# A change to a kernel

A Trainium2 kernel in raw Bass. Each change is traced through the code before it is run; then its result is given, and at the end why.

## The inputs

From the reference program:

~~~python
kernel_name = 'mk_flamingo_gated_d4_seqx_r8_d970b9'
~~~

The reference program's inputs, by name, type and shape:

~~~text
x: float32 [4, 256, 256]
ctx_512: float32 [4, 256, 64]
g_xattn: float32 [4]
g_ffn: float32 [4]
L0_xattn_Wq: float32 [64, 64]
L0_xattn_Wk: float32 [64, 64]
L0_xattn_gamma_raw: float32 []
L0_ffn_gate_w: float32 [16, 256]
L0_ffn_w13: float32 [16, 352, 256]
L0_ffn_w2: float32 [16, 256, 176]
L0_ffn_sw13: float32 [704, 256]
L0_ffn_sw2: float32 [256, 352]
L1_xattn_Wq: float32 [2048, 256]
L1_xattn_w_kc_q: float32 [16, 128, 192]
L1_xattn_w_kc_kv: float32 [16, 128, 64]
L1_xattn_W_qr: float32 [16, 192, 64]
L1_xattn_W_kr: float32 [16, 64, 64]
L1_xattn_Wo: float32 [256, 2048]
L1_ffn_w1: float32 [704, 256]
L1_ffn_w2: float32 [704, 256]
L1_ffn_w3: float32 [256, 704]
L2_xattn_Wc: float32 [256, 256]
L2_xattn_bc: float32 [256]
L2_ffn_W_base: float32 [256, 256]
L2_ffn_b_base: float32 [256]
L2_ffn_W_router: float32 [8, 256]
L2_ffn_A_w: float32 [8, 8, 256]
L2_ffn_B_w: float32 [8, 256, 8]
L3_xattn_Wq: float32 [256, 256]
L3_xattn_Wkv_expand: float32 [512, 64]
L3_xattn_Wout: float32 [256, 256]
L3_ffn_Wr: float32 [256, 8]
L3_ffn_br: float32 [8]
L3_ffn_Wd: float32 [8, 256, 16]
L3_ffn_bd: float32 [8, 16]
L3_ffn_Wu: float32 [8, 16, 256]
L3_ffn_bu: float32 [8, 256]
~~~

## The kernel

This version passes the check below. Parts that the changes do not touch are left out, as marked.

~~~python
from contextlib import ExitStack
import concourse.bass as bass
from concourse import mybir
F32 = mybir.dt.float32
BF16 = mybir.dt.bfloat16
ACT = mybir.ActivationFunctionType
ALU = mybir.AluOpType
AX = mybir.AxisListType.X
P = 128
NB = 4
S = 256
D = 256
TILES = NB * S // P
# ... lines 14 to 21 left out
PART = E0 + 1
H1 = 704
CH1 = -(-H1 // P)
E2, R2 = 8, 8
E3, R3 = 8, 16
LOW = -3.0e38
BONUS = 3.0 * (1.0 - 1.0 / 625.0)
KEY_HEADS = {"grouped": 4, "causal": NH}
ROWS = 6 * 16
ALL_ROWS = ROWS + 3
FOLD_AT = 3
# ... lines 33 to 46 stand in the diff
    projected = [(0, "q", b, 0), (1, "k", b, 0)] if phase == "causal" else []
    values = [(5 - t, "v", b, t) for t in range(2)]
# ... lines 49 to 54 stand in the diff
        return [(h % 2, "s", b, h) for h in (2 * n, 2 * n + 1)] if b < NB and 0 <= n < NH // 2 else []
    order = sum(front(phase, 0), [])
    for hp in range(NH // 2 + 1):
        if stacked:
# ... lines 59 to 64 left out
    if stacked:
        order += sum(front(phase, 1), [])
    for b in range(NB):
        ahead = b + 1 < NB
# ... lines 69 to 74 stand in the diff
            if stacked:
                order += scores(b + 1, hp - 1)
            if hp and (phase == "latent" or hp % 2 == 0):
                order.append((6, "o", b, hp - 1 if phase == "latent" else hp // 2 - 1))
            if not stacked:
                order += scores(b + 1, hp)
            elif ahead and hp < NH // 2:
# ... lines 82 to 89 stand in the diff
            order.append((7, "max", b + 1, 0))
            if not stacked:
                order.append((7, "turn", b + 1, 0))
# ... lines 93 to 98 stand in the diff
    for b in range(NB):
        order += [("router", b, 0), ("combine", b, 0)]
# ... lines 101 to 109 left out
    for phase in PHASES:
        if phase in ATTENTIONS:
# ... lines 112 to 117 left out
BANK_FILLS = all_fills()
def fills_before(phase, bank):
    for n, key in enumerate(BANK_FILLS[bank]):
        if key[0] in PHASES[PHASES.index(phase):]:
            return n
    return len(BANK_FILLS[bank])
def fill(phase, bank, b, k):
    return fills_before(phase, bank) + b * FILLS[phase][bank] + k + 1
def fill_at(phase, what, b, k=0):
    for bank, keys in BANK_FILLS.items():
        if (phase, what, b, k) in keys:
            return bank, keys.index((phase, what, b, k)) + 1
    raise KeyError((phase, what, b, k))
def build(nc, a, out):
    with ExitStack() as ctx:
        def sb(name, shape, dt=F32):
            return ctx.enter_context(nc.sbuf_tensor(name, shape, dt))
        def sem(name):
            return ctx.enter_context(nc.semaphore(name))
        PS = ctx.enter_context(nc.psum_tensor("PS", [P, 8, 512], F32))
        X = sb("X", [P, TILES, D])
        XN = sb("XN", [P, 2, D])
        XT = [sb(f"XT{p}", [P, 2, S]) for p in range(2)]
# ... lines 141 to 146 left out
        ident = sb("ident", [P, P])
        identb = sb("identb", [P, P], BF16)
        ones = sb("ones", [P, P])
        gates = sb("gates", [P, 9])
        TG = sb("TG", [P, 9])
# ... lines 152 to 163 left out
        NMAX = sb("NMAX", [P, 2])
        EX = sb("EX", [P, 2, 16])
        Z = sb("Z", [P, 2])
        RZ = sb("RZ", [P, 2])
        SC = sb("SC", [P, 2, 18])
        T8 = sb("T8", [P, 2, 8])
        REP = sb("REP", [P, 2, 18])
        CM = sb("CM", [P, 2, PART])
        SU = sb("SU", [P, 2])
# ... lines 173 to 181 left out
            def cut(parts, *shape):
                n = 1
                for x in shape:
                    n *= x
                v = flat[0:parts, at[0]:at[0] + n]
                at[0] += n
                assert at[0] <= flat.shape[1]
                if len(shape) == 2:
                    return v.rearrange("p (a b) -> p a b", a=shape[0])
                if len(shape) == 3:
                    return v.rearrange("p (a b c) -> p a b c", a=shape[0], b=shape[1])
                return v
            return cut
        arena = sb("arena", [P, 8992])
# ... lines 196 to 202 left out
        cut = areas(arena, 0)
# ... lines 204 to 206 left out
        NM = cut(P, 2, NH)
        NMT = cut(NH, S)
# ... lines 209 to 214 stand in the diff
        fold_c = sb("fold_c", [P, 4, DC])
        wqk0 = sb("wqk0", [DC, 2, DC])
        qk0 = areas(W_d_flat, 0)(DC, 2, NB * S)
        mlp_w = sb("mlp_w", [P, 4 * H1 + CH1 * D])
        cut = areas(mlp_w, 0)
# ... lines 220 to 230 left out
        cut = areas(W_d_flat, 0)
# ... lines 232 to 234 left out
        cut = areas(mlp_w, 0)
        KS = [half(cut, ALL_ROWS, NH, S) for _ in range(2)]
        NM3, RM = sb("NM3", [NH, 3, S], BF16), sb("RM", [NH, S])
        cut = areas(W_g[:, :, :].rearrange("p a b -> p (a b)"), 0)
# ... lines 239 to 241 left out
        wb_2 = cut(P, 2, D)
        ra_2 = cut(P, 2, E2 + E2 * R2)
        bt_2 = cut(E2 * R2, D)
        biasb_2 = cut(1, D)
        cut = areas(W_u[:, :, :].rearrange("p a b -> p (a b)"), 0)
# ... lines 247 to 249 left out
        dr_3 = cut(P, 2, E3 * R3 + E3)
        bdr_3 = cut(1, E3 * R3 + E3)
        wu_3 = cut(E3 * R3, D)
        bu_3 = cut(E3, D)
# ... lines 254 to 258 left out
        cut = areas(mlp_w, 0)
# ... lines 260 to 263 left out
        HD = areas(arena, 0)(P, CH1, S)
        HW = sb("HW", [P, 2, P])
# ... lines 266 to 271 stand in the diff
        filled = [sem(f"bank_filled{k}") for k in range(8)]
        drained = [sem(f"bank_drained{k}") for k in range(8)]
        consts_set = sem("consts_set")
        ident_ready = sem("ident_ready")
        first_loaded = sem("first_loaded")
        fold_loaded = [sem(f"fold_loaded{n}") for n in range(2)]
        down_loaded = sem("down_loaded")
        router_loaded = sem("router_loaded")
        expert_loaded = [sem(f"expert_loaded{k}") for k in range(3)]
        rope_loaded = sem("rope_loaded")
        mlp_loaded = sem("mlp_loaded")
        late_loaded = sem("late_loaded")
# ... lines 284 to 286 left out
        gates_ready = sem("gates_ready")
        qk_filled, qk_copied = sem("qk_filled"), sem("qk_copied")
        sim_filled, sim_scaled, sg_ready = sem("sim_filled"), sem("sim_scaled"), sem("sg_ready")
        masked = sem("masked")
        graph_added = sem("graph_added")
        mv_ready, rstd_ready, xn_ready = sem("mv_ready"), sem("rstd_ready"), sem("xn_ready")
        nmax_ready, comb_ready = sem("nmax_ready"), sem("comb_ready")
        tanh_ready, h_used = sem("tanh_ready"), sem("h_used")
        kv_ready = sem("kv_ready")
        max_placed, max_split = sem("max_placed"), sem("max_split")
        parts_ready, ones_set = sem("parts_ready"), sem("ones_set")
        abs_ready, thr_ready, ternary_ready = sem("abs_ready"), sem("thr_ready"), sem("ternary_ready")
# ... lines 299 to 305 stand in the diff
                for p in range(2):
                    body(j * 2 + p, p, (j * 2 + 1) if p == 0 else (j * -2 + 2))
        def pre_no(phase, b):
            return PHASES.index(phase) * NB + b + 1
        N_FIRST = 5
        @block.sync
        def _(sp):
            xv = a["x"].rearrange("(t p) d -> p t d", p=P)
            sp.dma_start(ctxT[0:DC, :], a["ctxT"]).then_inc(first_loaded, 16)
            sp.dma_start(wqk0[:, :, :], a["wqk0"]).then_inc(first_loaded, 16)
            sp.dma_start(ident[:, :], a["ident"]).then_inc(first_loaded, 16)
            sp.dma_start(gates[:, :], a["gates"]).then_inc(first_loaded, 16)
# ... lines 318 to 359 left out
            def place_max(phase):
                for b in range(NB):
                    if phase == "latent":
                        bank, value = fill_at(phase, "max", b)
                        sp.wait_ge(drained[bank], value)
                        sp.dma_start(qT1[b % 2][DC:DC + 1, :, :], NMT).then_inc(max_placed, 16)
                        continue
                    sp.wait_ge(max_split, b + 1 + (NB if phase == "causal" else 0))
                    for part in range(3):
                        row = ROWS + part
                        sp.dma_start(QS[b % 2][row:row + 1, :, :], NM3[:, part, :]).then_inc(max_placed, 16)
            place_max("latent")
            sp.wait_ge(filled[6], fill("ternary", 6, NB - 1, 0))
            for p in range(2):
                sp.dma_start(KS[p][ROWS:ALL_ROWS, :, :], a["key_ones"]).then_inc(ones_set, 16)
            place_max("grouped")
# ... lines 376 to 382 stand in the diff
        @block.gpsimd
        def _(pool):
            def rstd(n, first=False):
                pool.wait_ge(mv_ready, n + 1)
                if not first:
                    pool.wait_ge(xn_ready, n)
                pool.tensor_tensor(RS[:, :], MV[:, :, 1], eps[:, :], ALU.add).then_inc(g_step, 1)
                pool.wait_ge(g_step, n + 1)
                pool.tensor_tensor(RS[:, :], RS[:, :], neg_half[:, :], ALU.pow).then_inc(rstd_ready, 1)
# ... lines 392 to 395 left out
            BASE = NB
            def prepare(phase):
                def body(b, p, nb):
                    rstd(pre_no(phase, b) + BASE)
                return body
# ... lines 401 to 432 left out
            for k, (w, c) in enumerate(((w12[:, 0:2, :], 0), (w12[:, 2:4, :], 1), (w3[:, 0:5, :], 2),
# ... lines 434 to 441 left out
                pool.wait_ge(ternary_ready, 3 * k + 2)
# ... lines 443 to 455 stand in the diff
            act.activation(TG[:, 0:8], gates[:, 0:8], ACT.Tanh)
            act.activation(TG[:, 8:9], gates[:, 8:9], ACT.Tanh, scale=0.5).then_inc(gates_ready, 1)
            act.activation(identb[:, :], ident[:, :], ACT.Copy).then_inc(ident_ready, 1)
            for k in range(2):
                act.wait_ge(qk_filled, k + 1)
                act.activation(qk0[:, k, :], PS[0:DC, 4 + 2 * k:6 + 2 * k, :].rearrange("p a b -> p (a b)"),
                               ACT.Copy).then_inc(qk_copied, 1)
# ... lines 463 to 471 left out
            def evacuate(phase, what, b, k, *copies):
                bank, value = fill_at(phase, what, b, k)
                act.wait_ge(filled[bank], value)
                for dst, src in copies:
                    last = act.activation(dst, src, ACT.Copy)
                last.then_inc(drained[bank], 1)
# ... lines 478 to 486 left out
            def xt_out(value, p):
                act.wait_ge(filled[7], value)
                act.activation(XT[p][:, :, :], PS[:, 7, :].rearrange("p (c s) -> p c s", c=2), ACT.Copy) \
                    .then_inc(drained[7], 1)
# ... lines 491 to 556 left out
            def ternary(b, p, nb):
                for k in range(CH1):
# ... lines 559 to 562 left out
                    else:
                        act.wait_ge(drained[(k + 1) % 3], fill("ternary", (k + 1) % 3, b, -1))
# ... lines 565 to 568 left out
            def values_out(phase, b):
                for t in range(2):
                    evacuate(phase, "v", b, t, (VB[b % 2][:, t, :], PS[:, 5 - t, :]))
            def stacks_out(phase, b, n):
                for bank, what, _, _ in stacks(phase, b, n):
# ... lines 574 to 579 stand in the diff
                    stacks_out(phase, 0, n)
                xt_out(fill_at(phase, "turn", 0)[1], 1)
                values_out(phase, 1)
                n = 512 if phase == "grouped" else 384
                for b in range(NB):
                    ahead = b < NB - 1
# ... lines 586 to 591 stand in the diff
                            act.wait_ge(filled[6], fill_at(phase, "o", b, g - 1)[1])
                        for e in range(2):
                            bank, value = fill_at(phase, "st", b, 2 * hp + e)
                            act.wait_ge(filled[bank], value)
                            act.activation(probs[:, s, e, 0:n], PS[:, bank, 0:n], ACT.Exp, scale=0.25) \
                                .then_inc(drained[bank], 1)
                        if ahead:
# ... lines 599 to 633 stand in the diff
            parts = [0]
            def part():
                k = parts[0] % 4
                parts[0] += 1
                dve.memset(carrier[:, k:k + 1], 0.0)
            def start(at_):
                done[0], done[1] = at_, 0
            def link(ins):
                ins.then_inc(v_step, 1)
                done[1] += 1
                dve.wait_ge(v_step, done[0] + done[1])
            def loop(name, body, count):
                base = v_total[0]
                def one(b, p, nb):
                    start(base + b * count)
                    body(b, p, nb)
                    assert done[1] == count, (name, done[1])
                pairs(dve, one)
                v_total[0] = base + NB * count
                start(v_total[0])
            v_total = [0]
            def stats(b):
                link(dve.bn_stats(BN[:, 0, :], X[:, b * 2, :]))
                link(dve.bn_stats(BN[:, 1, :], X[:, b * 2 + 1, :]))
                part()
                dve.bn_aggr(MV[:, 0, :], BN[:, 0, :])
                dve.bn_aggr(MV[:, 1, :], BN[:, 1, :]).then_inc(mv_ready, 1)
            def normalise(n, b, used):
                dve.wait_ge(rstd_ready, n + 1)
                if used is not None:
                    dve.wait_ge(filled[7], used)
                for i in range(2):
                    last = dve.tensor_scalar(XN[:, i, :], X[:, b * 2 + i, :], MV[:, i, 0:1], RS[:, i:i + 1],
                                             ALU.subtract, ALU.mult)
                last.then_inc(xn_ready, 1)
            def prepare_stats(phase, b, nb):
                stats(nb)
            def prepare_norm(phase, b, nb):
                normalise(pre_no(phase, b) + NB, nb, fill(phase, 7, b, -1))
            def add_residual(phase, b, k, gate):
                dve.wait_ge(filled[6], fill(phase, 6, b, k))
                xb = X[:, bass.ds(b * 2, 2), :]
                dve.scalar_tensor_tensor(xb, PS[:, 6, :].rearrange("p (a d) -> p a d", a=2), gate, xb,
                                         ALU.mult, ALU.add).then_inc(drained[6], 1)
                dve.wait_ge(drained[6], fill(phase, 6, b, k))
# ... lines 679 to 825 left out
            def sequence():
                start(v_total[0])
            def sequence_end():
                v_total[0] = done[0] + done[1]
                start(v_total[0])
            def prepare_next(phase, b, counted=False):
                nb = (b + 1) % NB
                if not counted:
# ... lines 834 to 840 stand in the diff
                xb = X[:, 2 * b:2 * b + 2, :]
                dve.scalar_tensor_tensor(xb, PS[:, bank, :].rearrange("p (a d) -> p a d", a=2), gate, xb,
                                         ALU.mult, ALU.add).then_inc(drained[bank], 1)
                dve.wait_ge(drained[bank], value)
            def maximum(phase, b, h):
# ... lines 846 to 849 left out
                if phase == "causal":
                    dve.tensor_reduce(NM[:, 0, h:h + 1], PS[:, bank, 0:P], AX, ALU.max, negate=True)
                    dve.tensor_reduce(NM[:, 1, h:h + 1], PS[:, bank, S:2 * S], AX, ALU.max,
                                      negate=True).then_inc(drained[bank], 1)
# ... lines 854 to 877 left out
            def ternary(b, p, nb):
# ... lines 879 to 920 left out
            def over_denominator(phase, b, g):
                bank, value = fill_at(phase, "den", b, g)
                dve.wait_ge(filled[bank], value)
# ... lines 924 to 929 stand in the diff
                prepare_next(phase, 0)
                for h in range(NH):
                    maximum(phase, 0, h)
                split_max(phase, 0)
# ... lines 934 to 949 stand in the diff
                    if b + 2 < NB:
                        split_operands(phase, b + 2)
                    over_denominator(phase, b, 3)
# ... lines 953 to 1030 stand in the diff
            pe.wait_ge(consts_set, 1)
            for k in range(8):
# ... lines 1033 to 1046 left out
            def begin(phase, what, b, k=0):
                bank, value = fill_at(phase, what, b, k)
                pe.wait_ge(drained[bank], value - 1)
                return bank
# ... lines 1051 to 1080 left out
            def turn(n, drain, value):
                pe.wait_ge(xn_ready, n + 1)
                if drain is not None:
                    pe.wait_ge(drained[7], drain)
                for c in range(2):
                    for i in range(2):
                        last = pe.transpose(PS[:, 7, c * S + i * P:c * S + (i + 1) * P],
                                            XN[:, i, c * P:(c + 1) * P], ident[:, :])
                last.then_inc(filled[7], 1)
            def prepare(phase, b):
                k = FILLS[phase][7] - 1
                turn(pre_no(phase, b) + NB, fill(phase, 7, b, k - 1), None)
            def free(phase, k, b, n):
                pe.wait_ge(drained[k], fill(phase, k, b, n - 1))
# ... lines 1095 to 1101 left out
            for b in range(NB):
# ... lines 1103 to 1128 left out
                def down(c):
# ... lines 1130 to 1134 left out
                    for f, e, f0, m in chunks(c):
                        for i in range(2):
                            last = mm(PS[:, 6, i * D:(i + 1) * D], H[0:m, c % 2, e, i * P:(i + 1) * P],
                                      W_d[0:m, f, :], start=f == 0 and i == 0, stop=f == CH0 - 1,
                                      skip_group_check=True)
# ... lines 1140 to 1171 left out
            def turned_max(phase, b):
# ... lines 1173 to 1175 left out
                bank = begin(phase, "max", b)
                for i in range(2):
                    last = pe.transpose(PS[0:NH, bank, i * P:(i + 1) * P], NM[:, i, :], ident[:, :])
# ... lines 1179 to 1185 stand in the diff
                else:
                    pe.wait_ge(drained[7], fill_at(phase, "turn", b - 1)[1])
# ... lines 1188 to 1279 left out
            def attention(phase):
# ... lines 1281 to 1348 left out
                def values(b, hp):
# ... lines 1350 to 1352 left out
                    for e in range(2):
# ... lines 1354 to 1357 left out
                        for t in range(2):
                            q0 = P if causal and t == 1 else 0
                            last = mm(PS[32 * j:32 * j + 32, 6, q0:S], VB[b % 2][:, t, h * 32:(h + 1) * 32],
                                      probs[:, s, e, t * S:t * S + S - q0], start=t == 0, stop=t == 1,
                                      skip_group_check=True)
                    last.then_inc(probs_used if s == 0 else filled[6], 1)
                def denominators(b, g):
                    bank, value = fill_at(phase, "o", b, g)
                    pe.wait_ge(drained[bank], value)
# ... lines 1367 to 1372 stand in the diff
                    if hp:
# ... lines 1374 to 1380 left out
                operands(1, "values")
# ... lines 1382 to 1387 stand in the diff
                    for hp in range(NH // 2 + 1):
# ... lines 1389 to 1397 left out
                        if ahead and hp < NH // 2:
# ... lines 1399 to 1406 stand in the diff
                        turned_max(phase, b + 1)
# ... lines 1408 to 1412 left out
                    for g in range(4):
                        pe.wait_ge(norm_ready, (b + (NB if causal else 0)) * 4 + g + 1)
                        for i in range(2):
# ... lines 1416 to 1477 stand in the diff
    import concourse.bacc as bacc
    from concourse.bass_utils import run_bass_kernel_spmd
    f32 = np.float32
# ... lines 1481 to 1536 left out
        for block, part in enumerate(pairings[keys]):
# ... lines 1538 to 1541 left out
    for name, w in (("wo_2", g["L2_xattn_Wc"]), ("wo_3", g["L3_xattn_Wout"])):
        o = np.zeros((NH, 32, D), f32)
        o[:, :16] = w.T.reshape(NH, 16, D)
        if name == "wo_2":
# ... lines 1546 to 1552 stand in the diff
    wd = g["L3_ffn_Wd"].transpose(1, 0, 2).reshape(D, E3 * R3)
    arrays["dr_3"] = chunked(np.concatenate([wd, g["L3_ffn_Wr"]], axis=1))
    arrays["bdr_3"] = np.concatenate([g["L3_ffn_bd"].reshape(-1), g["L3_ffn_br"]]).reshape(1, -1)
# ... lines 1556 to 1572 left out
~~~

## The check

Each version is built for the chip and then run in the instruction-level simulator with its race detector on. The run must end, and the outputs must be finite and agree with the reference within bounds. A version can fail by a data race, a semaphore race, a deadlock, NaN or inf, wrong values, a read of memory that it has not written, or a refusal by the build. The simulator fills memory that was never written with NaN and refuses most reads of bytes that still belong to an earlier tile.

## Change 1, to the kernel above

~~~diff
--- before.py
+++ after.py
@@ -33,14 +33,33 @@
 ROUNDS_AT = {1: (0, 1), 2: (2, 3), 3: (4, 5), 4: (6,), 5: (7,), 6: (8,), 7: (9,)}
 GRAPH_AT = 9
 TURN_AT = 11
-PHASES = ["moe", "latent", "ternary", "grouped", "lora", "causal", "adapter"]
+PHASES = ["moe", "latent", "ternary", "grouped", "causal"]
 ATTENTIONS = ("latent", "grouped", "causal")
 FILLS = {
     "moe": {0: 7, 1: 6, 2: 7, 3: 6, 4: 7, 5: 6, 6: 1},
     "ternary": {0: 2, 1: 2, 2: 2, 6: 1, 7: 1},
-    "lora": {0: 1, 1: 1, 6: 1, 7: 1},
-    "adapter": {0: 1, 1: 1, 6: 1, 7: 1},
 }
+def job(phase, b):
+    if phase == "grouped":
+        return ("lora", b - 1, b - 1) if b else None
+    return ("adapter", b - 1, NB + b - 1) if b else ("lora", NB - 1, NB - 1)
+def normalised():
+    order = []
+    for b in range(NB):
+        order += [("graph", b), ("moe", b)]
+    order += [("latent", b) for b in range(NB)] + [("ternary", b) for b in range(NB)] + [("grouped", 0)]
+    for phase in ("grouped", "causal"):
+        order.append((phase, 1))
+        for b in range(NB + (phase == "causal")):
+            if job(phase, b):
+                order.append(job(phase, b)[:2])
+            if b + 2 < NB:
+                order.append((phase, b + 2))
+            elif b + 2 == NB and phase == "grouped":
+                order.append(("causal", 0))
+    return order
+NORMALISED = normalised()
+JOB_TURN, JOB_DOWN, JOB_CHOICE, JOB_WEIGHTS, JOB_MIXED = 1, 2, 4, 5, 6
 def front(phase, b):
     if phase == "latent":
         return [], [(i % 2, "q", b, i) for i in range(NH // 2)]
@@ -49,6 +68,8 @@
     return values, projected
 def stacks(phase, b, n):
     return [(5, "qs", b, n)] + ([(4, "ks", b, n)] if n < KEY_HEADS[phase] // 2 else [])
+def turns_next(phase, b):
+    return b + 1 < NB and not (phase == "causal" and b + 2 == NB)
 def attention_fills(phase):
     stacked = phase != "latent"
     def scores(b, n):
@@ -69,6 +90,10 @@
         if ahead and not stacked:
             order += front(phase, b + 1)[1]
         for hp in range(NH // 2 + 1):
+            if stacked and job(phase, b) and hp == JOB_TURN:
+                order.append((7, "job_turn", b, 0))
+            if stacked and job(phase, b) and hp == JOB_DOWN:
+                order.append((7, "job_down", b, 0))
             if hp < NH // 2:
                 order += [(2 + h % 2, "st", b, h) for h in (2 * hp, 2 * hp + 1)] if stacked \
                     else [(2 + 2 * (hp % 2), "st", b, hp)]
@@ -82,8 +107,12 @@
                 order += stacks(phase, b + 1, hp)
             if stacked and hp in (3, 5):
                 order.append((7, "den", b, (hp - 3) // 2))
-            if stacked and ahead and hp == 7:
+            if stacked and job(phase, b) and hp == JOB_MIXED:
+                order.append((7, "job_mixed", b, 0))
+            if stacked and turns_next(phase, b) and hp == 7:
                 order.append((7, "turn", b + 1, 0))
+        if stacked and job(phase, b):
+            order.append((7, "job_y", b, 0))
         values, projected = front(phase, b + 2) if stacked and b + 2 < NB else ([], [])
         order += values
         if ahead:
@@ -93,6 +122,8 @@
         if stacked:
             order += [(7, "den", b, 2)] + projected + [(7, "den", b, 3)]
         order.append((6 if stacked else 7, "y", b, 0))
+    if phase == "causal":
+        order += [(7, "job_" + step, NB, 0) for step in ("turn", "down", "mixed", "y")]
     return order
 def moe_fills():
     order = [("fold", 0, k) for k in range(4)] + [("graph", 0, 0), ("turn", -1, 0)]
@@ -209,6 +240,7 @@
         RD = cut(P, 2, S)
         cut = areas(arena, 0)
         VB = [cut(P, 2, 512) for _ in range(2)]
+        XJ = cut(P, 2, S)
         cut = areas(arena, 4096 + 2048)
         OTN, OTR = cut(P, 4, S), cut(P, 4, S)
         fold_b = sb("fold_b", [96, 4, 2, DC])
@@ -266,6 +298,7 @@
         HWT = sb("HWT", [P, S])
         WT = sb("WT", [E3, S])
         LG = sb("LG", [P, 2, 14])
+        LR = sb("LR", [P, 2, E3 * R3 + E3])
         ctxN = sb("ctxN", [P, TILES, DC])
         ctxNs = sb("ctxNs", [P, TILES, DC])
         r1, r2 = sb("r1", [P, 2 * DC]), sb("r2", [P, 2 * DC])
@@ -299,7 +332,7 @@
         tanh1_ready = sem("tanh1_ready")
         probs_used = sem("probs_used")
         norm_ready, divided = sem("norm_ready"), sem("divided")
-        exp_ready = sem("exp_ready")
+        exp_ready, weighted = sem("exp_ready"), sem("weighted")
         block = ctx.enter_context(nc.Block())
         def pairs(eng, body):
             with eng.Fori(0, NB // 2) as j:
@@ -376,7 +409,8 @@
             place_max("causal")
             ov = out.rearrange("(t p) d -> p t d", p=P)
             for b in range(NB):
-                sp.wait_ge(drained[6], fill("adapter", 6, b, 0))
+                bank, value = fill_at("causal", "job_y", b + 1)
+                sp.wait_ge(drained[bank], value)
                 sp.dma_start(ov[:, 2 * b:2 * b + 2, :], X[:, 2 * b:2 * b + 2, :]).then_inc(stored, 16)
             sp.wait_ge(stored, 16 * NB)
         LATE = 16 * 18
@@ -443,13 +477,8 @@
                 pool.tensor_tensor(wf, wf, less[0:parts, 0:n], ALU.subtract).then_inc(ternary_ready, 1)
                 pool.wait_ge(ternary_ready, 3 * k + 3)
             pairs(pool, prepare("ternary"))
-            for b in range(NB):
-                rstd(pre_no("grouped", b) + BASE)
-            pairs(pool, prepare("lora"))
-            for b in range(NB):
-                rstd(pre_no("causal", b) + BASE)
-            for b in range(NB - 1):
-                rstd(pre_no("adapter", b) + BASE)
+            for n in range(NORMALISED.index(("grouped", 1)), len(NORMALISED)):
+                rstd(n)
         @block.scalar
         def _(act):
             act.wait_ge(first_loaded, 16 * N_FIRST)
@@ -574,6 +603,19 @@
                     to = QS if what == "qs" else KS
                     evacuate(phase, what, b, n, (to[b % 2][0:ROWS, 2 * n:2 * n + 2, :], PS[0:ROWS, bank, :]
                                                  .rearrange("p (a s) -> p a s", a=2)))
+            def job_turned(phase, b):
+                evacuate(phase, "job_turn", b, 0, (XJ, PS[:, 7, :].rearrange("p (c s) -> p c s", c=2)))
+            def job_exp(phase, b):
+                act.wait_ge(nmax_ready, NB + job(phase, b)[2] + 1)
+                for i in range(2):
+                    last = act.activation(EX[:, i, 0:E3], LG[:, i, 0:E3], ACT.Exp, bias=NMAX[:, i:i + 1],
+                                          accum_out=Z[:, i:i + 1])
+                last.then_inc(exp_ready, 1)
+            def job_mixed(phase, b):
+                if job(phase, b)[0] == "lora":
+                    evacuate(phase, "job_mixed", b, 0, (HWT[0:E2 * R2, :], PS[0:E2 * R2, 7, 0:S]))
+                else:
+                    evacuate(phase, "job_mixed", b, 0, (HWT[:, :], PS[:, 7, 0:S]), (WT[:, :], PS[0:E3, 7, S:2 * S]))
             def attention(phase):
                 values_out(phase, 0)
                 for n in range(NH // 2):
@@ -586,6 +628,11 @@
                     half = 4 * b if phase == "grouped" else 4 * b + 4 * NB
                     for hp in range(NH // 2):
                         s, g = hp % 2, hp // 2
+                        if job(phase, b):
+                            if hp == JOB_TURN:
+                                job_turned(phase, b)
+                            if hp == JOB_DOWN + 1:
+                                job_exp(phase, b)
                         if g and s == 0:
                             act.wait_ge(probs_used, half + g)
                         elif g:
@@ -599,35 +646,18 @@
                             stacks_out(phase, b + 1, hp)
                         if s == 0 and g:
                             evacuate(phase, "o", b, g - 1, (OTR[:, g - 1, :], PS[:, 6, 0:S]))
-                        if ahead and hp == 7:
+                        if job(phase, b) and hp == JOB_MIXED:
+                            job_mixed(phase, b)
+                        if turns_next(phase, b) and hp == 7:
                             xt_out(fill_at(phase, "turn", b + 1)[1], b % 2)
                     evacuate(phase, "o", b, 3, (OTR[:, 3, :], PS[:, 6, 0:S]))
                     if b + 2 < NB:
                         values_out(phase, b + 2)
             attention("grouped")
-            def lora(b, p, nb):
-                act.wait_ge(nmax_ready, NB + b + 1)
-                for i in range(2):
-                    last = act.activation(EX[:, i, 0:E2], LG[:, i, 0:E2], ACT.Exp, bias=NMAX[:, i:i + 1])
-                last.then_inc(exp_ready, 1)
-                act.wait_ge(filled[1], fill("lora", 1, b, 0))
-                act.activation(HWT[0:E2 * R2, :], PS[0:E2 * R2, 1, 0:S], ACT.Copy).then_inc(drained[1], 1)
-                xt_out(fill("lora", 7, b, 0), 1 - p)
-            pairs(act, lora)
             attention("causal")
-            def adapter(b, p, nb):
-                act.wait_ge(nmax_ready, 2 * NB + b + 1)
-                for i in range(2):
-                    last = act.activation(EX[:, i, 0:E3], LG[:, i, 0:E3], ACT.Exp, bias=NMAX[:, i:i + 1],
-                                          accum_out=Z[:, i:i + 1])
-                last.then_inc(exp_ready, 1)
-                act.wait_ge(filled[1], fill("adapter", 1, b, 0))
-                act.activation(HWT[:, :], PS[:, 1, 0:S], ACT.Copy)
-                act.activation(WT[:, :], PS[0:E3, 1, S:2 * S], ACT.Copy).then_inc(drained[1], 1)
-                if b < NB - 1:
-                    xt_out(fill("adapter", 7, b, 0), 1 - p)
-            for b in range(NB):
-                adapter(b, b % 2, None)
+            job_turned("causal", NB)
+            job_exp("causal", NB)
+            job_mixed("causal", NB)
         @block.vector
         def _(dve):
             done = [0, 0]
@@ -834,7 +864,13 @@
                     stats(nb)
                 at_ = [n + 1 for n, key in enumerate(BANK_FILLS[7])
                        if key == (phase, "turn", b - 1, 0)] or [fills_before(phase, 7)]
-                normalise(pre_no(phase, b) + NB, nb, at_[0])
+                if phase == "latent":
+                    normalise(pre_no(phase, b) + NB, nb, at_[0])
+                    return
+                if b and job(phase, b - 1):
+                    at_ = [fill_at(phase, "job_turn", b - 1)[1]]
+                n = NORMALISED.index((phase, b + 1) if b + 1 < NB else ("causal", 0))
+                normalise(n, nb, at_[0])
             def output(phase, b, gate):
                 bank, value = fill_at(phase, "y", b)
                 dve.wait_ge(filled[bank], value)
@@ -924,6 +960,75 @@
                 dve.reciprocal(RD[:, g % 2, :], PS[:, bank, 0:S]).then_inc(drained[bank], 1)
                 dve.wait_ge(drained[bank], value)
                 dve.tensor_tensor(OTN[:, g, :], OTR[:, g, :], RD[:, g % 2, :], ALU.mult).then_inc(norm_ready, 1)
+            def job_norm(phase, b):
+                kind, of, _ = job(phase, b)
+                before = [n + 1 for n, key in enumerate(BANK_FILLS[7])
+                          if n < fill_at(phase, "job_turn", b)[1] and key[1] in ("turn", "job_turn")]
+                normalise(NORMALISED.index((kind, of)), of, before[-1] - (before[-1] == fill_at(
+                    phase, "job_turn", b)[1]))
+            def job_down(phase, b):
+                kind, _, number = job(phase, b)
+                bank, value = fill_at(phase, "job_down", b)
+                dve.wait_ge(filled[bank], value)
+                n = E2 * R2 + E2 if kind == "lora" else E3 * R3 + E3
+                dve.tensor_copy(LR[:, :, 0:n], PS[:, bank, 0:2 * n].rearrange("p (a n) -> p a n", a=2)) \
+                    .then_inc(drained[bank], 1)
+                dve.wait_ge(drained[bank], value)
+                link(dve.tensor_scalar(LG[:, :, 0:8], LR[:, :, n - 8:n], 0.0 if kind == "lora" else BONUS, None,
+                                       ALU.add))
+                dve.tensor_reduce(NMAX[:, :], LG[:, :, 0:8], AX, ALU.max, negate=True).then_inc(nmax_ready, 1)
+                dve.wait_ge(nmax_ready, NB + number + 1)
+            def job_choice(phase, b):
+                kind, _, number = job(phase, b)
+                dve.wait_ge(exp_ready, number + 1)
+                if kind == "adapter":
+                    link(dve.reciprocal(RZ[:, :], Z[:, :]))
+                    for i in range(2):
+                        last = dve.tensor_scalar(LG[:, i, 0:E3], EX[:, i, 0:E3], RZ[:, i:i + 1], None, ALU.mult)
+                    link(last)
+                for i in range(2):
+                    last = dve.max(T8[:, i, :], LG[:, i, 0:8])
+                link(last)
+                link(dve.memset(T8[:, :, 2:8], LOW))
+                for i in range(2):
+                    last = dve.match_replace(REP[:, i, 0:14], T8[:, i, :], LG[:, i, :],
+                                             -3.3e38 if kind == "lora" else 0.0)
+                link(last)
+                if kind == "lora":
+                    link(dve.tensor_tensor(SC[:, :, 0:8], LG[:, :, 0:8], REP[:, :, 0:8], ALU.not_equal))
+                    link(dve.tensor_tensor(SC[:, :, 0:8], SC[:, :, 0:8], EX[:, :, 0:8], ALU.mult))
+                else:
+                    link(dve.tensor_tensor(SC[:, :, 0:8], LG[:, :, 0:8], REP[:, :, 0:8], ALU.subtract))
+            def job_weights(phase, b):
+                kind = job(phase, b)[0]
+                link(dve.tensor_reduce(SU[:, :], SC[:, :, 0:8], AX, ALU.add))
+                link(dve.reciprocal(SU[:, :], SU[:, :]))
+                for i in range(2):
+                    last = dve.tensor_scalar(CM[:, i, 0:8], SC[:, i, 0:8], SU[:, i:i + 1],
+                                             2.0 if kind == "lora" else 1.0, ALU.mult, ALU.mult)
+                link(last)
+                for i in range(2):
+                    if kind == "lora":
+                        w = CM[:, i, 0:E2].unsqueeze(2).to_broadcast([P, E2, R2])
+                        last = dve.tensor_tensor(HW[:, i, 0:E2 * R2].rearrange("p (e r) -> p e r", e=E2),
+                                                 LR[:, i, 0:E2 * R2].rearrange("p (e r) -> p e r", e=E2), w,
+                                                 ALU.mult)
+                    else:
+                        w = CM[:, i, 0:E3].unsqueeze(2).to_broadcast([P, E3, R3])
+                        last = dve.scalar_tensor_tensor(HW[:, i, :].rearrange("p (e r) -> p e r", e=E3),
+                                                        LR[:, i, 0:E3 * R3].rearrange("p (e r) -> p e r", e=E3),
+                                                        0.0, w, ALU.max, ALU.mult)
+                last.then_inc(weighted, 1)
+            def job_output(phase, b):
+                kind, of, _ = job(phase, b)
+                bank, value = fill_at(phase, "job_y", b)
+                dve.wait_ge(filled[bank], value)
+                xb = X[:, 2 * of:2 * of + 2, :]
+                dve.scalar_tensor_tensor(xb, PS[:, bank, :].rearrange("p (a d) -> p a d", a=2),
+                                         TG[:, 6:7] if kind == "lora" else TG[:, 7:8], xb,
+                                         ALU.mult, ALU.add).then_inc(drained[bank], 1)
+                dve.wait_ge(drained[bank], value)
+            JOB_STEPS = {0: job_norm, JOB_DOWN: job_down, JOB_CHOICE: job_choice, JOB_WEIGHTS: job_weights}
             def attention(phase, gate):
                 sequence()
                 split_operands(phase, 0)
@@ -934,16 +1039,24 @@
                 split_operands(phase, 1)
                 for b in range(NB):
                     ahead = b < NB - 1
+                    work_on = JOB_STEPS if job(phase, b) else {}
+                    if work_on:
+                        stats(job(phase, b)[1])
                     for hp in range(NH // 2 + 1):
+                        if hp in work_on:
+                            work_on[hp](phase, b)
                         if ahead and hp:
                             maximum(phase, b + 1, 2 * hp - 2)
                             maximum(phase, b + 1, 2 * hp - 1)
+                        if turns_next(phase, b):
                             if hp == 4:
                                 stats((b + 2) % NB)
                             if hp == 6:
                                 prepare_next(phase, b + 1, True)
                         if hp in (3, 5):
                             over_denominator(phase, b, (hp - 3) // 2)
+                    if work_on:
+                        job_output(phase, b)
                     if ahead:
                         split_max(phase, b + 1)
                     over_denominator(phase, b, 2)
@@ -953,78 +1066,13 @@
                     output(phase, b, gate)
                 sequence_end()
             attention("grouped", TG[:, 2:3])
-            def top_two():
-                part()
-                for i in range(2):
-                    last = dve.max(T8[:, i, :], LG[:, i, 0:8])
-                link(last)
-            def lora(b, p, nb):
-                dve.wait_ge(filled[0], fill("lora", 0, b, 0))
-                n = E2 + E2 * R2
-                ps = PS[:, 0, 0:2 * n].rearrange("p (a n) -> p a n", a=2)
-                link(dve.tensor_copy(LG[:, :, 0:E2], ps[:, :, 0:E2]))
-                top_two()
-                dve.tensor_scalar(NMAX[:, :], T8[:, :, 0], -1.0, None, ALU.mult).then_inc(nmax_ready, 1)
-                dve.wait_ge(nmax_ready, NB + b + 1)
-                link(dve.memset(T8[:, :, 2:8], LOW))
-                part()
-                for i in range(2):
-                    last = dve.match_replace(REP[:, i, 0:14], T8[:, i, :], LG[:, i, :], -3.3e38)
-                link(last)
-                link(dve.tensor_tensor(SC[:, :, 0:E2], LG[:, :, 0:E2], REP[:, :, 0:E2], ALU.not_equal))
-                dve.wait_ge(exp_ready, b + 1)
-                link(dve.tensor_tensor(SC[:, :, 0:E2], SC[:, :, 0:E2], EX[:, :, 0:E2], ALU.mult))
-                link(dve.tensor_reduce(SU[:, :], SC[:, :, 0:E2], AX, ALU.add))
-                link(dve.reciprocal(SU[:, :], SU[:, :]))
-                for i in range(2):
-                    last = dve.tensor_scalar(CM[:, i, 0:E2], SC[:, i, 0:E2], SU[:, i:i + 1], 2.0,
-                                             ALU.mult, ALU.mult)
-                link(last)
-                for i in range(2):
-                    w = CM[:, i, 0:E2].unsqueeze(2).to_broadcast([P, E2, R2])
-                    last = dve.tensor_tensor(HW[:, i, 0:E2 * R2].rearrange("p (e r) -> p e r", e=E2),
-                                             ps[:, i, E2:n].rearrange("p (e r) -> p e r", e=E2), w, ALU.mult)
-                last.then_inc(drained[0], 1)
-                prepare_stats("lora", b, nb)
-                prepare_norm("lora", b, nb)
-                add_residual("lora", b, 0, TG[:, 6:7])
-            loop("lora", lora, 11)
             attention("causal", TG[:, 3:4])
-            for b in range(NB):
-                start(v_total[0])
-                dve.wait_ge(filled[0], fill("adapter", 0, b, 0))
-                n = E3 * R3 + E3
-                ps = PS[:, 0, 0:2 * n].rearrange("p (a n) -> p a n", a=2)
-                link(dve.tensor_scalar(LG[:, :, 0:E3], ps[:, :, E3 * R3:n], BONUS, None, ALU.add))
-                dve.tensor_reduce(NMAX[:, :], LG[:, :, 0:E3], AX, ALU.max, negate=True).then_inc(nmax_ready, 1)
-                dve.wait_ge(exp_ready, NB + b + 1)
-                link(dve.reciprocal(RZ[:, :], Z[:, :]))
-                for i in range(2):
-                    last = dve.tensor_scalar(LG[:, i, 0:E3], EX[:, i, 0:E3], RZ[:, i:i + 1], None, ALU.mult)
-                link(last)
-                top_two()
-                link(dve.memset(T8[:, :, 2:8], LOW))
-                part()
-                for i in range(2):
-                    last = dve.match_replace(REP[:, i, 0:14], T8[:, i, :], LG[:, i, :], 0.0)
-                link(last)
-                link(dve.tensor_tensor(SC[:, :, 0:E3], LG[:, :, 0:E3], REP[:, :, 0:E3], ALU.subtract))
-                link(dve.tensor_reduce(SU[:, :], SC[:, :, 0:E3], AX, ALU.add))
-                link(dve.reciprocal(SU[:, :], SU[:, :]))
-                for i in range(2):
-                    last = dve.tensor_scalar(CM[:, i, 0:E3], SC[:, i, 0:E3], SU[:, i:i + 1], None, ALU.mult)
-                link(last)
-                for i in range(2):
-                    w = CM[:, i, 0:E3].unsqueeze(2).to_broadcast([P, E3, R3])
-                    last = dve.scalar_tensor_tensor(HW[:, i, :].rearrange("p (e r) -> p e r", e=E3),
-                                                    ps[:, i, 0:E3 * R3].rearrange("p (e r) -> p e r", e=E3),
-                                                    0.0, w, ALU.max, ALU.mult)
-                last.then_inc(drained[0], 1)
-                if b < NB - 1:
-                    stats(b + 1)
-                    normalise(pre_no("adapter", b) + NB, b + 1, fill("adapter", 7, b, -1))
-                add_residual("adapter", b, 0, TG[:, 7:8])
-                v_total[0] += done[1]
+            sequence()
+            stats(NB - 1)
+            for step in sorted(JOB_STEPS):
+                JOB_STEPS[step]("causal", NB)
+            job_output("causal", NB)
+            sequence_end()
         @block.tensor
         def _(pe):
             mm = pe.matmul
@@ -1179,7 +1227,11 @@
                 last.then_inc(filled[bank], 1)
             def turned_next(phase, b):
                 bank, value = fill_at(phase, "turn", b)
-                turn(pre_no(phase, b) + NB, value - 1, None)
+                if phase == "latent":
+                    n = pre_no(phase, b) + NB
+                else:
+                    n = NORMALISED.index((phase, b + 1) if b + 1 < NB else ("causal", 0))
+                turn(n, value - 1, None)
             def xt_there(phase, b):
                 if b == 0:
                     pe.wait_ge(drained[7], fills_before(phase, 7))
@@ -1367,6 +1419,46 @@
                     bank = begin(phase, "den", b, g)
                     mm(PS[:, bank, 0:S], sel_den[:, :], OTR[:, g, :], start=True, stop=True) \
                         .then_inc(filled[bank], 1)
+                def job_turn(b):
+                    turn(NORMALISED.index(job(phase, b)[:2]), fill_at(phase, "job_turn", b)[1] - 1, None)
+                def job_down(b):
+                    lora = job(phase, b)[0] == "lora"
+                    bank = begin(phase, "job_down", b)
+                    n = E2 * R2 + E2 if lora else E3 * R3 + E3
+                    for i in range(2):
+                        y = PS[:, bank, i * n:(i + 1) * n]
+                        for c in range(2):
+                            last = mm(y, XJ[:, c, i * P:(i + 1) * P], (ra_2 if lora else dr_3)[:, c, :],
+                                      start=c == 0, stop=lora and c == 1)
+                        if not lora:
+                            last = mm(y, ones[0:1, :], bdr_3, start=False, stop=True)
+                    last.then_inc(filled[bank], 1)
+                def job_mixed(b):
+                    kind, _, number = job(phase, b)
+                    pe.wait_ge(weighted, number + 1)
+                    bank = begin(phase, "job_mixed", b)
+                    for i in range(2):
+                        last = pe.transpose(PS[:, bank, i * P:(i + 1) * P], HW[:, i, :], ident[:, :])
+                        if kind == "adapter":
+                            last = pe.transpose(PS[0:E3, bank, S + i * P:S + (i + 1) * P], CM[:, i, 0:E3],
+                                                ident[:, :])
+                    last.then_inc(filled[bank], 1)
+                def job_y(b):
+                    lora = job(phase, b)[0] == "lora"
+                    bank = begin(phase, "job_y", b)
+                    for i in range(2):
+                        y = PS[:, bank, i * D:(i + 1) * D]
+                        tokens = slice(i * P, (i + 1) * P)
+                        if lora:
+                            mm(y, HWT[0:E2 * R2, tokens], bt_2, start=True, stop=False)
+                            for c in range(2):
+                                mm(y, XJ[:, c, tokens], wb_2[:, c, :], start=False, stop=False)
+                            last = mm(y, ones[0:1, :], biasb_2, start=False, stop=True)
+                        else:
+                            mm(y, HWT[:, tokens], wu_3, start=True, stop=False)
+                            last = mm(y, WT[:, tokens], bu_3, start=False, stop=True)
+                    last.then_inc(filled[bank], 1)
+                job_steps = {JOB_TURN: job_turn, JOB_DOWN: job_down, JOB_MIXED: job_mixed}
                 operands(0, "values")
                 operands(0, "projected")
                 for hp in range(NH // 2 + 1):
@@ -1382,6 +1474,7 @@
                 operands(1, "projected")
                 for b in range(NB):
                     ahead = b < NB - 1
+                    work_on = job_steps if job(phase, b) else {}
                     before = NB + (3 * NB if causal else 0)
                     pe.wait_ge(max_placed, (b * 3 + before + 3) * 16)
                     pe.wait_ge(ones_set, 32)
@@ -1399,8 +1492,12 @@
                             stacked(b + 1, hp, "ks")
                         if hp in (3, 5):
                             denominators(b, (hp - 3) // 2)
-                        if ahead and hp == 7:
+                        if hp in work_on:
+                            work_on[hp](b)
+                        if turns_next(phase, b) and hp == 7:
                             turned_next(phase, b + 1)
+                    if work_on:
+                        job_y(b)
                     if b + 2 < NB:
                         operands(b + 2, "values")
                     if ahead:
@@ -1416,62 +1513,12 @@
                             last = mm(PS[:, bank, i * D:(i + 1) * D], OTN[:, g, i * P:(i + 1) * P], wo[:, g, :],
                                       start=g == 0 and i == 0, stop=g == 3, skip_group_check=True)
                     last.then_inc(filled[bank], 1)
+                if causal:
+                    for step in sorted(job_steps):
+                        job_steps[step](NB)
+                    job_y(NB)
             attention("grouped")
-            def lora(b, p, nb):
-                free("lora", 7, b, 0)
-                free("lora", 0, b, 0)
-                n = E2 + E2 * R2
-                for i in range(2):
-                    for c in range(2):
-                        last = mm(PS[:, 0, i * n:(i + 1) * n], XT[p][:, c, i * P:(i + 1) * P], ra_2[:, c, :],
-                                  start=c == 0, stop=c == 1)
-                last.then_inc(filled[0], 1)
-                free("lora", 6, b, 0)
-                for i in range(2):
-                    y = PS[:, 6, i * D:(i + 1) * D]
-                    for c in range(2):
-                        mm(y, XT[p][:, c, i * P:(i + 1) * P], wb_2[:, c, :], start=c == 0 and i == 0, stop=False,
-                           skip_group_check=True)
-                    mm(y, ones[0:1, :], biasb_2, start=False, stop=False, skip_group_check=True)
-                pe.wait_ge(drained[0], fill("lora", 0, b, 0))
-                free("lora", 1, b, 0)
-                for i in range(2):
-                    last = pe.transpose(PS[:, 1, i * P:(i + 1) * P], HW[:, i, :], ident[:, :])
-                last.then_inc(filled[1], 1)
-                prepare("lora", b)
-                pe.wait_ge(drained[1], fill("lora", 1, b, 0))
-                for i in range(2):
-                    last = mm(PS[:, 6, i * D:(i + 1) * D], HWT[0:E2 * R2, i * P:(i + 1) * P], bt_2,
-                              start=False, stop=True, skip_group_check=True)
-                last.then_inc(filled[6], 1)
-            pairs(pe, lora)
             attention("causal")
-            for b in range(NB):
-                p = b % 2
-                free("adapter", 7, b, 0)
-                free("adapter", 0, b, 0)
-                n = E3 * R3 + E3
-                for i in range(2):
-                    for c in range(2):
-                        mm(PS[:, 0, i * n:(i + 1) * n], XT[p][:, c, i * P:(i + 1) * P], dr_3[:, c, :],
-                           start=c == 0, stop=False)
-                    last = mm(PS[:, 0, i * n:(i + 1) * n], ones[0:1, :], bdr_3, start=False, stop=True)
-                last.then_inc(filled[0], 1)
-                pe.wait_ge(drained[0], fill("adapter", 0, b, 0))
-                free("adapter", 1, b, 0)
-                for i in range(2):
-                    pe.transpose(PS[:, 1, i * P:(i + 1) * P], HW[:, i, :], ident[:, :])
-                    last = pe.transpose(PS[0:E3, 1, S + i * P:S + (i + 1) * P], CM[:, i, 0:E3], ident[:, :])
-                last.then_inc(filled[1], 1)
-                if b < NB - 1:
-                    prepare("adapter", b)
-                pe.wait_ge(drained[1], fill("adapter", 1, b, 0))
-                free("adapter", 6, b, 0)
-                for i in range(2):
-                    y = PS[:, 6, i * D:(i + 1) * D]
-                    mm(y, HWT[:, i * P:(i + 1) * P], wu_3, start=True, stop=False)
-                    last = mm(y, WT[:, i * P:(i + 1) * P], bu_3, start=False, stop=True)
-                last.then_inc(filled[6], 1)
 def kernel(**inputs):
     import ml_dtypes
     import numpy as np
@@ -1546,7 +1593,7 @@
             o[0, 16] = g["L2_xattn_bc"]
         arrays[name] = chunked(o.reshape(512, D))
     arrays["wb_2"] = chunked(g["L2_ffn_W_base"].T)
-    ra = np.concatenate([g["L2_ffn_W_router"], g["L2_ffn_A_w"].reshape(-1, D)]).T
+    ra = np.concatenate([g["L2_ffn_A_w"].reshape(-1, D), g["L2_ffn_W_router"]]).T
     arrays["ra_2"] = chunked(ra)
     arrays["bt_2"] = g["L2_ffn_B_w"].transpose(0, 2, 1).reshape(E2 * R2, D)
     arrays["biasb_2"] = g["L2_ffn_b_base"].reshape(1, D)
~~~

### Trace

**Step 1, hunks in order.**
- Schedule head: "lora" and "adapter" leave `PHASES` and `FILLS`; `job`, `normalised`, `NORMALISED` and the `JOB_*` constants arrive.
- `turns_next` and new bank 7 entries in `attention_fills`: job_turn, job_down, job_mixed, job_y, plus a causal tail at b = NB.
- Buffers: `XJ` in the arena after `VB`, `LR` [128,2,136], semaphore `weighted`.
- SP: stores wait on `drained[7]` of causal job_y.
- Pool: `rstd(n)` over the rest of `NORMALISED`.
- ACT: `job_turned`, `job_exp`, `job_mixed` placed in the hp loop and the tail; old loops removed.
- DVE: `prepare_next` re-indexed; job steps write LR, LG, NMAX, T8, REP, SC, SU, CM, HW; X updated in `job_output`.
- PE: `turned_next` re-indexed; four job functions on bank 7; old loops removed.
- Host: the columns of `ra_2` are swapped.

**Step 2, normalisation numbers.** `NORMALISED` holds 8 graph/moe, 4 latent and 4 ternary entries, then (grouped,0) at 16. Latent uses `pre_no + NB` = 4+b+1+4 = 9+b, the index of latent b+1. Ternary gives 13..16. The pool therefore resumes at 17 = (grouped,1). List from 17: g1, g2, lora0, g3, lora1, c0, lora2, c1, lora3, c2, adapter0, c3, adapter1, adapter2, adapter3. DVE order: `prepare_next(grouped,0)` g1; b=0 hp6 g2; b=1 hp0 lora0, hp6 g3; b=2 lora1, then c0; b=3 lora2. Causal: c1, lora3, c2, adapter0, c3, adapter1, adapter2, tail adapter3. The two lists are identical, and one `stats` precedes each, so `mv_ready`, `rstd_ready` and `xn_ready` all mean n+1.

**Step 3, is X at the right stage?** c0 is normalised in grouped b=2, after lora0's `job_output` in b=1. c1 follows lora1 (b=2), c2 follows lora2 (b=3), c3 at causal b=1 follows lora3 at causal b=0. Adapter0 at causal b=1 follows `output` of causal 0. Each X update ends in a DVE wait on `drained`, so the following `stats` reads finished data.

In `prepare_next`, b=1 of grouped has no previous job and waits for turn 0; for any other b from 1 up in grouped and causal it waits for `job_turn` of b-1, the latest reader. `job_norm` has `n < fill_at(...)[1]`, which includes job_turn itself, so `before[-1]` equals the value and one is subtracted. For job b=1 that means the fill just before job_turn, den 3 of b=0, which follows turn 1. No self-wait. Causal `prepare_next(0)` waits `fills_before`, past the grouped b=3 job_turn.

**Step 5, bank 7 order.** List per b below NB with a job: job_turn, job_down, den 0, den 1, job_mixed, turn b+1 (where `turns_next` holds), job_y, max (where `ahead` holds), den 2, den 3. PE: hp1 turn, hp2 down, hp3 and hp5 `denominators`, hp6 mixed, hp7 `turned_next`, then `job_y`, then `turned_max`. They match. Drainers: ACT, DVE, DVE, DVE, ACT, ACT, DVE. Each fill first waits `drained >= value-1`, so no foreign increment can meet a wait.

**Step 6, a cycle across engines?** ACT hp1 begins by waiting for job_turn, which PE issues at the end of its hp1. Up to there PE needs the hp0 probabilities and stack 0, both from ACT hp0, and `xn_ready` from DVE hp0. DVE hp2 waits for job_down from the end of PE hp2; the scores there need maxima from DVE hp1, not hp2. ACT hp3 waits for `nmax_ready` from DVE hp2. DVE hp4 waits for `exp_ready` from ACT hp3. PE hp6 waits for `weighted` from DVE hp5 and den 1 drained there. PE hp7 waits for ACT hp6's mixed drain, whose inputs come from PE hp6. `job_y` waits for ACT hp7's xt_out, filled by PE hp7. Every wait points back. Some PE loop lines are left out; their order is taken from the fill list.

**Step 7, counters.** `nmax_ready` starts at NB after moe; the job value NB+number+1 runs 5..12. `exp_ready` and `weighted` run 1..8. The tail has job(causal,4) = ("adapter",3,7), and its four fills exist in the list.

**Step 8, buffers between jobs.** XJ is read by job_down and, for lora, by `job_y`; ACT rewrites it only after the next job_turn fill. TensorE matmuls complete in program order per the Trainium skill's TensorE page, so that fill covers the older reads. HWT and WT are rewritten after the next job_mixed fill, likewise covered. HW and CM are rewritten after `job_output` waited for job_y. LG, NMAX, EX, Z: the DVE rewrite follows the `exp_ready` wait, and the ACT rewrite follows the next `nmax_ready`.

**Step 9, does XJ cover live arena data?** VB takes floats 0..2047, XJ 2048..2559, OTN begins at 6144. NM 32 + NMT 256 + RD 512 = 800, and 8192+800 = 8992, which fits those three at the arena's end. The offset "4096 + 2048" suggests probabilities from 4096. HD ends at 1536. The three cut lines are left out, but nothing printed touches 2048..2559 in stacked phases.

**Step 10, XT parity.** Grouped turn 3 goes to XT[b%2] = XT[0] at b=2, holding c0; batch 2's `split_operands` used XT[0] at the end of b=0. `xt_there` of causal 0 waits for all grouped drains. Causal turns 0, 1, 2 exist, exactly those needed for batches 1..3.

**Step 11, values and shapes.** job_down widths: 2×72=144 and 2×136=272, inside 512 fp32. Each i is a finished group before the next `start`, so cleared has_written bits do no harm, as the Trainium skill's PSUM page has it. Logits sit in n-8:n: the swapped `ra_2` puts them at 64:72, `dr_3` at 128:136. `stop=lora and c == 1` leaves the adapter group open for the bias. Lora still transposes all 128 columns of HW, as the removed loop did before any adapter wrote them; its initial fill is not printed. LG 8:14 is likewise preset elsewhere. All DVE read-after-writes carry `link` or a wait.

**Step 12, removed lines.** `part()` no longer stands before `dve.max` and `match_replace`. It only wrote `carrier`, and the `link` waits remain; whether the builder needs that spacer is not shown. The removed loops held no load wait, so the weight waits lie earlier, in lines left out. Lora now runs from grouped b=1 and adapter from causal b=1; the single `LATE` count suggests one full wait. LR adds 1088 bytes; the SBUF total cannot be formed.

**Step 13, SP.** Store b waits for job_y at b+1, adapter b's drain, which is on the X write itself. Nothing writes X[b] later.

**Step 14, weighing.** No fault followed from the printed lines. The riskiest access is ACT's rewrite of XJ under `job_y`, closed by `evacuate`'s wait on the next job_turn fill. Residual doubt lies in the dropped `part()`, the unseen load waits and the space. The forecast is a pass.

Verdict before the run: it passes the check (chance of passing: 76 in 100).

### Result

The version passed the check.

## Why change 1 passed

A near version failed with a data race:

~~~text
RaceCondition: Single-core race (core 0)
WRITE(arena) without proper synchronization with prior op WRITE(arena) which is DVE instruction #814, but this WRITE is only synchronized with DVE instructions through #813.
Prior Instruction I-3518 : DVE TensorReduce wait:S[bank_filled0]>=102 out=[dt.float32@arena_set+8192:[[8992, 128], [16, 2]]] in=[dt.float32@PS_set:[[4096, 128], [256, 2], [1, 256]]] op=AluOpType.max axis=AxisListType.X negate=True  update:S[bank_drained0]++1
[cut]
~~~

From that version to this one:

~~~diff
--- before.py
+++ after.py
@@ -241,7 +241,7 @@
         cut = areas(arena, 0)
         VB = [cut(P, 2, 512) for _ in range(2)]
+        XJ = cut(P, 2, S)
         cut = areas(arena, 4096 + 2048)
         OTN, OTR = cut(P, 4, S), cut(P, 4, S)
-        XJ = cut(P, 2, S)
         fold_b = sb("fold_b", [96, 4, 2, DC])
         fold_c = sb("fold_c", [P, 4, DC])
~~~

The easiest place to break was where `XJ` sits in the arena. In the passing version it follows `VB`: two cuts of 2 × 512 floats fill 0 to 2047, so `XJ = cut(P, 2, S)` takes 2048 to 2559, clear of `OTN, OTR` from 6144.

The near version cut it after `OTN, OTR`, which take 2048 floats from `areas(arena, 4096 + 2048)` and end at 8192. `XJ` then covered 8192 to 8703. The message prints a DVE TensorReduce with ALU max and negate writing at arena offset 8192 in the pattern [16, 2], two elements 16 apart, which fits one head's column of `NM`. Taking `NM`, `NMT` and `RD` as consecutive from there, they fill 8192 to 8991, so `XJ` lay over all of `NM` and `NMT` and 224 floats of `RD`.

The message does not name the later write. It is likely the ScalarE copy in `job_turned`: its `evacuate` waits for the job_turn fill, which orders it with the readers of `XN` and `XJ` but not with the score maxima on DVE. The rule that two engines' writes to the same bytes need a wait comes from the message. With `XJ` behind `VB`, the bytes are disjoint and the job_turn fill is enough: PE fills it after the earlier matmuls that read `XJ`.

On a chip. No chip run of this version is shown, and a pass in the simulator leaves that open.

The trace in hindsight. The forecast was right. Step 9 decided it: it placed `XJ` at 2048 to 2559 and summed 32 + 256 + 512 = 800 up to 8992. The message confirms the start of `NM` at 8192, which step 9 inferred without the three cut lines before it. Step 14 ranked the reuse of `XJ` between jobs above its placement; the near version shows placement as a real danger. The pass settles, for the simulator, the doubts about the dropped `part()`, the weight waits, the preset of `LG` and `HW`, and the SBUF space. Steps 6, 9, 11 and 12 rested partly on left-out lines.

To carry over. When work of one phase is interleaved into another and gains a buffer in a shared arena, add up the float ranges of every tensor live in that phase. Check that the new range is disjoint from those another engine writes, besides checking the buffer's own fill and drain waits.
